# A change to a kernel

A Trainium2 kernel in raw Bass. Each change is traced through the code before it is run; then its result is given, and at the end why.

## The inputs

From the reference program:

~~~python
kernel_name = 'mk_vit_tower_d1_tok_img256_r4_30f2f9'
~~~

The reference program's inputs, by name, type and shape:

~~~text
x: float32 [4, 64, 64, 64]
L0_tok_qkv_w: float32 [192, 64]
L0_tok_qkv_b: float32 [192]
L0_tok_proj_w: float32 [64, 64]
L0_tok_proj_b: float32 [64]
L0_attn_W_dbc: float32 [64, 48]
L0_attn_W_dt: float32 [16, 64]
L0_attn_b_dt: float32 [64]
L0_attn_A_log: float32 [64, 16]
L0_attn_D: float32 [64]
L0_ffn_router_w: float32 [32, 64]
L0_ffn_router_b: float32 [32]
L0_ffn_W1: float32 [32, 64, 16]
L0_ffn_b1: float32 [32, 16]
L0_ffn_W2: float32 [32, 16, 64]
L0_ffn_b2: float32 [32, 64]
~~~

## The kernel

This version passes the check below. Parts that the changes do not touch are left out, as marked.

~~~python
from contextlib import ExitStack
import concourse.bass as bass
from concourse import mybir
F32 = mybir.dt.float32
I32 = mybir.dt.int32
BF16 = mybir.dt.bfloat16
ALU = mybir.AluOpType
ACT = mybir.ActivationFunctionType
AX = mybir.AxisListType
P = 128
C = 64
NH, HD = 8, 8
# ... lines 13 to 16 left out
SLOTS = BATCH * L // P
QUADS = SLOTS // 4
# ... lines 19 to 22 left out
NE, HID = 32, 16
# ... lines 24 to 28 left out
BLK = 504
# ... lines 30 to 32 left out
K_IDENT = 0
# ... lines 34 to 43 left out
def vit_layer(nc, x, qkv_w, qkv_b, proj_w, proj_b, w_dbc, w_dt, b_dt, a_log, d_skip,
              router_w, router_b, w1, b1, w2, b2, consts, out):
    ctx = ExitStack()
    with ctx:
        def sb(name, shape, dt=F32):
            return ctx.enter_context(nc.sbuf_tensor(name, shape, dt))
        def sem(name):
            return ctx.enter_context(nc.semaphore(name))
        psum = ctx.enter_context(nc.psum_tensor("psum", [P, 8, 512], F32))
        banks = [psum[:, i, :] for i in range(8)]
        kc = sb("kc", [P, K_END])
        h_all = sb("h_all", [P, SLOTS, C])
# ... lines 56 to 68 left out
        ident = kc[:, K_IDENT:K_IDENT + P]
# ... lines 70 to 74 left out
        moe = dict(w1x=sb("w1x", [P, NE, HID]), w2x=sb("w2x", [P, 4, C]), b1c=sb("b1c", [P, 4]),
                   b2p=sb("b2p", [96, C], BF16), b2r=sb("b2r", [96, C]), rw=sb("rw", [NE, 2, C]),
                   rwx=sb("rwx", [P, 2, NE]), rb_row=sb("rb_row", [P, NE]))
        with ExitStack() as stages:
# ... lines 79 to 111 left out
            x_turned, x_even, x_odd = sem("x_turned"), sem("x_even"), sem("x_odd")
# ... lines 113 to 115 left out
            xin = h_all[:, :, :]
            def copy_x(eng, op, n, *kind):
                rho, j, c4 = n // 8, n // 2 % 4, n % 2
                eng.wait_ge(x_turned, n + 1)
                bank = banks[4 + n % 4][:, :].rearrange("p (c a b) -> p c a b", c=4, a=32)
                for arr, r_step, c_step in ((xT, 8, 1), (xT_cols, 1, 8)):
                    at = j * WIN + rho * r_step + c4 * 4 * c_step
                    a = arr[:, at:at + 1]
                    dst = bass.AP(tensor=a.tensor, offset=a.offset,
# ... lines 125 to 135 left out
            with nc.Block() as block:
# ... lines 137 to 155 left out
                def _(act):
# ... lines 157 to 164 left out
                    for n in range(0, 16, 2):
                        copy_x(act, act.activation, n, ACT.Copy).then_inc(x_even, 1)
                    act.wait_ge(bias_ready, 1)
                    for m in range(32):
                        dst, psum_in, bias, scale = copy_qk(act, m, m % 2)
                        act.activation(dst, psum_in, ACT.Identity, bias=bias, scale=scale).then_inc(qk_act, 1)
# ... lines 171 to 174 left out
                def _(pool):
# ... lines 176 to 185 left out
                    for qk in range(2):
                        for eta in range(2):
# ... lines 188 to 198 left out
                            for w in range(2):
                                q = slice(64 * w, 64 * w + 64)
                                a, b = (rtmp[q, k].rearrange("p v (g n) -> p v g n", g=4) for k in range(2))
                                i = pool.tensor_tensor(rot[q, qk, eta, :, :, w, :], a, b, ALU.add)
# ... lines 203 to 216 left out
                def _(pe):
                    pe.wait_ge(kc_in, 16)
                    pe.wait_ge(w_in, 16 * 6)
                    pe.transpose(banks[2][:, 0:P], wraw[:, :, :], ident)
# ... lines 221 to 228 left out
                    for n in range(16):
# ... lines 230 to 233 left out
                        for c in range(4):
                            t0 = rho * SIDE + j * 16 + c4 * 8 + c * 2
                            t = pe.transpose(banks[4 + n % 4][:, c * P:c * P + P], xin[:, t0:t0 + 2, :], ident)
                        t.then_inc(x_turned, 1)
# ... lines 238 to 244 left out
                    for half in range(2):
                        if half == 1:
                            pe.wait_ge(scan_in, 16 * 9)
                            pe.transpose(banks[0][0:RANK, 0:P], wd[:, 0:RANK], ident).then_inc(wdt_turned, 1)
# ... lines 249 to 266 left out
                def _(dve):
# ... lines 268 to 286 left out
                    for qk in range(2):
# ... lines 288 to 293 left out
                        dve.tensor_tensor(rbias[:, qk, :], rbias[:, qk, :], rb_t[:, :], ALU.add).then_inc(prep, 1)
# ... lines 295 to 297 left out
                    for n in range(1, 16, 2):
# ... lines 299 to 302 left out
                        if n == 3:
                            dve.tensor_reduce(w_mean[:, :], banks[2][:, 3 * C:4 * C], AX.X, ALU.add, negate=True
# ... lines 305 to 308 left out
                        if n == 5:
                            dve.wait_ge(w_out_set, 1)
                            for r in range(2):
                                q = slice(64 * r, 64 * r + 64)
                                dve.scalar_tensor_tensor(w_out[q, r, C:P], w_mean[q, :].broadcast_to([C, C]), 1.0 / C,
                                                         banks[2][q, 3 * C:4 * C], ALU.mult, ALU.add
# ... lines 315 to 317 left out
                    dve.tensor_reduce(nmean[:, :], banks[3][:, 0:C], AX.X, ALU.add, negate=True).then_inc(mean_done, 1)
                    dve.wait_ge(mean_done, 1)
                    dve.scalar_tensor_tensor(bias_c[:, :], nmean[:, :].broadcast_to([P, C]), 1.0 / C, banks[3][:, 0:C],
                                             ALU.mult, ALU.add).then_inc(mean_done, 1)
                    for m in range(32):
                        dst, psum_in, bias, scale = copy_qk(dve, m, 1 - m % 2)
                        dve.tensor_scalar(dst, psum_in, scale, bias, ALU.mult, ALU.add).then_inc(qk_dve, 1)
# ... lines 325 to 334 left out
            t = dict(
                at, **moe, psum=psum, banks=banks, h_all=h_all, u_all=u_all, w_out=w_out, bias_c=bias_c, bias_col=bias_col,
# ... lines 337 to 340 left out
def fetch_qk(sp, t, i):
    qkT, raw, qk_staged = t["qkT"], t["raw"], t["qk_staged"]
    for eta in range(2):
        for g in range(4):
            a, b = 64 * eta + 16 * g, 32 * g + 16 * eta
            sp.dma_start(raw[b:b + 16, i % 2, :, :, :].rearrange("p q k s -> p q (k s)"),
                         qkT[a:a + 16, :, bass.ds(i * 256, 256)]).then_inc(qk_staged[i % 2], 16)
def fetch_x(sp, t, i):
    a = t["xT"][:, bass.ds(i * (2 * WIN) + i // 16 * (L // 2), L // 2 + 2 * WIN)]
    src = bass.AP(tensor=a.tensor, offset=a.offset, ap=[list(a.ap[0]), [L // 2, 2], [1, 2 * WIN]],
# ... lines 351 to 361 left out
def attention(t, sem, take):
    kc, h_all, xT, qkT, u_all, banks, psum = (t[n] for n in ("kc", "h_all", "xT", "qkT", "u_all", "banks", "psum"))
    w_v, w_out, bias_c = t["w_v"], t["w_out"], t["bias_c"]
    ident = kc[:, K_IDENT:K_IDENT + P]
# ... lines 366 to 370 left out
    o_t = take([P, 2 * P])
# ... lines 372 to 377 left out
    xh = take([P, 4, C])
# ... lines 379 to 384 left out
    inv_done, o_done, proj_done = sem("inv_done"), sem("o_done"), sem("proj_done")
    o_turned, o_copied = sem("o_turned"), sem("o_copied")
    h_done, xc_done, xc_biased = sem("h_done"), sem("xc_done"), sem("xc_biased")
    sq_done, ssum_done, var_done = sem("sq_done"), sem("ssum_done"), sem("var_done")
    rstd_done, xh_done = sem("rstd_done"), sem("xh_done")
    u_turned, u_copied = sem("u_turned"), sem("u_copied")
    LAST = QUADS + 3
    def steps(eng, body, ahead):
        for i in range(-2, LAST + 1):
            ahead(i)
            body(i, i % 2)
    def live(i, lag):
        return 0 <= i - lag < QUADS
    def first(i, lag=0):
        return i - lag <= 0
# ... lines 400 to 409 left out
    def run_pool(pool, ahead):
        pool.memset(mhalf[:, :], -0.5).then_inc(power_set, 1)
        pool.wait_ge(power_set, 1)
        def body(i, par):
            if live(i, 3):
# ... lines 415 to 417 left out
                if not first(i, 3):
                    pool.wait_ge(u_turned, i - 3)
                pool.tensor_tensor(xh[:, :, :], xc[:, 1 - par, :, :],
                                   rstd[:, :].unsqueeze(2).broadcast_to([P, 4, C]), ALU.mult
                                   ).then_inc(xh_done, 1)
            if live(i, 2):
                pool.wait_ge(xc_done, i - 1)
                pool.tensor_tensor(xc[:, par, :, :], xc[:, par, :, :],
                                   bias_c[:, :].unsqueeze(1).broadcast_to([P, 4, C]), ALU.add).then_inc(xc_biased, 1)
                pool.wait_ge(xc_biased, i - 1)
                if not first(i, 2):
# ... lines 429 to 436 left out
    def run_pe(pe, ahead):
        pe.wait_ge(ones_set, 2)
        def scores(i):
            pe.wait_ge(k_masked, i + 1)
            pe.wait_ge(q_masked, i + 1)
            if not first(i):
# ... lines 443 to 451 left out
        def turn(i, f):
            pe.wait_ge(prob_done, i * 2 + (f + 1))
            for half in range(2):
                if f == 0 and half == 1:
                    pe.wait_ge(v_copied, i * 2 + 2)
                if not (first(i) and f == 0):
                    pe.wait_ge(prob_t_done, i * 4 + (2 * f + half - 1))
                for n in range(4):
                    at = half * 8 + n * 2
                    m = pe.transpose(banks[4 + half][:, n * P:n * P + P], prob[:, f, at:at + 2, :], ident)
                m.then_inc(turned, 1)
        def products(i, par, f):
            pe.wait_ge(prob_t_done, i * 4 + (2 * f + 2))
            if f == 0:
                pe.wait_ge(v_copied, i * 2 + 2)
                if not first(i):
                    pe.wait_ge(o_done, i)
# ... lines 469 to 479 left out
        def turn_o(i):
            pe.wait_ge(o_done, i + 1)
            if not first(i):
                pe.wait_ge(h_done, i)
                pe.wait_ge(xc_done, i)
            for p in range(2):
                m = pe.transpose(banks[7][:, p * P:p * P + P].rearrange("p (r w c) -> p w r c", w=2, c=8),
                                 o_st[:, 16 * p:16 * p + 16, :], ident)
            m.then_inc(o_turned, 1)
        def turn_u(i, now):
            pe.wait_ge(xh_done, i + 1)
            pe.wait_ge(o_done, min(now, QUADS))
            if now >= QUADS:
                pe.wait_ge(u_copied, i)
            for n in range(2):
                m = pe.transpose(banks[6][:, n * P:n * P + P], xh[:, 2 * n:2 * n + 2, :], ident)
            m.then_inc(u_turned, 1)
        def values(i):
            pe.wait_ge(x_staged, i * 16 + 16)
            if not first(i):
# ... lines 500 to 506 left out
        def project(i):
            pe.wait_ge(o_copied, i + 1)
            for p in range(2):
                m = pe.matmul(banks[7][:, p * 2 * P:p * 2 * P + 2 * P], o_t[:, p * P:p * P + P],
# ... lines 511 to 531 left out
    def run_act(act, ahead, amid):
# ... lines 533 to 535 left out
        def copy_t(i, f):
            for half in range(2):
                act.wait_ge(turned, i * 4 + (2 * f + half + 1))
                if half == 0 and not first(i):
                    act.wait_ge(pv_done, i * 4 + (2 * f - 2))
                act.activation(prob_t[:, f, 4 * half:4 * half + 4, :].rearrange("p j q -> p (j q)"),
                               banks[4 + half][:, :], ACT.Copy).then_inc(prob_t_done, 1)
        def copy_v(i, par):
            act.wait_ge(v_done, i * 2 + 2)
            if not first(i, 1):
                act.wait_ge(pv_done, i * 4 - 4)
            for e in range(2):
                q = slice(64 * e, 64 * e + 64)
                dst = v_st[q, par, :, :, :, 9 * e:9 * e + 8].rearrange("p s w n d -> p (s w n) d")
                act.activation(dst, banks[5][q, 0:256].rearrange("p (s d) -> p s d", d=HD), ACT.Copy
                               ).then_inc(v_copied, 1)
        def copy_o(i):
            act.wait_ge(o_turned, i + 1)
            if not first(i):
                act.wait_ge(proj_done, i)
            act.activation(o_t[:, :], banks[7][:, 0:2 * P], ACT.Copy).then_inc(o_copied, 1)
        projected = banks[7].rearrange("p (s o d) -> p s o d", s=4, o=2)
        act.wait_ge(ones_set, 2)
        def body(i, par):
            if live(i, 4):
# ... lines 561 to 563 left out
                act.activation(raster(u_all, at), banks[6][:, 0:256].rearrange(
                    "p (k r x) -> p k r x", k=2, r=8), ACT.Copy).then_inc(u_copied, 1)
# ... lines 566 to 575 left out
            if live(i, 1):
                act.wait_ge(proj_done, i)
                if not first(i, 2):
                    act.wait_ge(xh_done, i - 2)
                act.activation(xc[:, 1 - par, :, :], projected[:, :, 1, :], ACT.Copy).then_inc(xc_done, 1)
                act.activation(h_all[:, bass.ds(i * 4 - 4, 4), :], projected[:, :, 0, :], ACT.Copy
                               ).then_inc(h_done, 1)
        steps(act, body, ahead)
    def run_dve(dve, ahead):
        def lower(i, f):
# ... lines 586 to 589 left out
            if not first(i):
# ... lines 591 to 594 left out
        def normalise(i):
# ... lines 596 to 599 left out
            if not first(i):
                dve.wait_ge(o_turned, i)
            dve.tensor_tensor(o_st[:, :, :], pv[:, :, 0:HD], inv[:, :].unsqueeze(2).broadcast_to([P, 32, HD]), ALU.mult
                              ).then_inc(o_done, 1)
        def body(i, par):
# ... lines 605 to 609 left out
            if live(i, 2):
                dve.wait_ge(sq_done, i - 1)
                dve.tensor_reduce(ssum[:, :], sq[:, :, :], AX.X, ALU.add).then_inc(ssum_done, 1)
                dve.wait_ge(ssum_done, i - 1)
                dve.tensor_scalar(var[:, :], ssum[:, :], 1.0 / C, LN_EPS, ALU.mult, ALU.add
# ... lines 615 to 618 left out
def raster(arr, at):
    a = arr[:, bass.ds(at, 7 * SIDE + 32)]
    return bass.AP(tensor=a.tensor, offset=a.offset, ap=[list(a.ap[0]), [16, 2], [SIDE, 8], [1, 16]],
# ... lines 622 to 635 left out
def both_stages(nc, ctx, t, work, moe):
    router_w, router_b, w1, b1, w2, b2 = moe
    w1x, w2x, b1c, b2p, b2r, rwx, rb_row, rw = (
        t[n] for n in ("w1x", "w2x", "b1c", "b2p", "b2r", "rwx", "rb_row", "rw"))
    kc, psum, u, y, du, later, w_delta, wd, b_col, d_col, bias_col, a_neg = (
        t[n] for n in ("kc", "psum", "u", "y", "du", "later", "w_delta", "wd", "b_col", "d_col", "bias_col", "a_neg"))
    ident = kc[:, K_IDENT:K_IDENT + P]
    def sb(name, shape, dt=F32):
        return ctx.enter_context(nc.sbuf_tensor(name, shape, dt))
# ... lines 645 to 650 left out
    STEP = 1024
# ... lines 652 to 659 left out
    RING = 3
# ... lines 661 to 715 left out
    def rest(eng, mine, some, start, full, near, none=lambda states: None):
        with eng.If(some > 0):
            with eng.Fori(SLOW, NS) as n:
                start(n)
                is_far = eng.value_load(alive_n[0:1, bass.ds(n, 1)], min_val=0, max_val=P)
                is_near = eng.value_load(alive_n[0:1, bass.ds(n + NS, 1)], min_val=0, max_val=P)
# ... lines 722 to 732 left out
    with nc.Block() as block:
        @block.sync
        def _(sp):
            def ahead(i):
# ... lines 737 to 740 left out
                if 5 <= i < 9:
                    g = i - 5
                    sp.dma_start(b1c[:, g:g + 1], b1[8 * g:8 * g + 8, :].rearrange("e (h o) -> (e h) o", o=1)
# ... lines 744 to 754 left out
        def _(pe):
            def z(k):
                pe.wait_ge(u_copied, QUADS if CHUNK[k][0] else QUADS // 2)
# ... lines 758 to 770 left out
            def ahead(i):
                if i == QUADS - 1:
                    pe.wait_ge(low_done, 2 * QUADS)
                    z(0)
                if i == QUADS:
                    z(1)
                if i == QUADS + 2:
# ... lines 778 to 813 left out
            def accumulate():
                pe.wait_ge(tail_prod, 4)
                for n in range(NS):
                    m = pe.matmul(psum[:, 7, 0:P], ident, tail_a[:, n * P:n * P + P], start=(n == 0), stop=(n == NS - 1))
# ... lines 818 to 847 left out
        def _(act):
            def below(k):
                act.wait_ge(z_done, k + 1)
                b = Z_BANK[k]
                act.activation(tmp(k), psum[:, b:b + 2, :].rearrange("p b n -> p (b n)"), ACT.Relu,
                               bias=knee_b[:, 0:1], scale=-1.0).then_inc(below_done, 1)
            def grown(k):
                act.wait_ge(below_done, k + 1)
                act.activation(tmp(k), tmp(k), ACT.Exp, scale=-1.0, bias=knee[:, 0:1]).then_inc(e_done, 1)
            def logged(k):
                act.wait_ge(e_done, k + 1)
                act.activation(tmp(k), tmp(k), ACT.Ln, bias=1.0).then_inc(ln_done, 1)
            def ahead(i):
                if i == QUADS:
                    logged(0)
                if i == QUADS + 1:
                    grown(1)
                if i == QUADS + 3:
                    below(2)
                    grown(2)
            def amid(i):
                if i == QUADS - 1:
                    act.wait_ge(knee_set, 2)
                    for par in range(2):
                        act.wait_ge(qk_staged[par], QUADS // 2 * 128)
                    below(0)
                    grown(0)
                if i == QUADS:
                    below(1)
                if i == QUADS + 1:
# ... lines 878 to 885 left out
            for m in range(2):
# ... lines 887 to 890 left out
                act.activation(tail_b[:, k], tail_a[:, k], ACT.Ln, bias=eps[:, 0:1]).then_inc(tail_ln, 1)
# ... lines 892 to 907 left out
            def logarithm(q, r):
# ... lines 909 to 913 left out
                act.activation(log_cum, cums[r], ACT.Ln, bias=eps[:, 0:1]).then_inc(lnc_done, 1)
# ... lines 915 to 938 left out
            def skipped(k):
                act.activation(block_of(y, k), block_of(u, k), ACT.Identity, bias=bias_col[:, 0:1], scale=d_col[:, 0:1]).then_inc(y_set, 1)
# ... lines 941 to 971 left out
        def _(pool):
            def ahead(i):
# ... lines 974 to 991 left out
                pool.tensor_copy(b2p[:, :], b2r[:, :]).then_inc(b2_split, 1)
                pool.wait_ge(b2_split, 1)
                done = 1
                for j in range(1, 3):
                    for k in range(j, 3):
                        q = slice(32 * k, 32 * k + 32)
                        pool.tensor_tensor(b2r[q, :], b2r[q, :], b2p[q, :], ALU.subtract).then_inc(b2_split, 1)
                        done += 1
                        pool.wait_ge(b2_split, done)
                        pool.tensor_copy(b2p[q, :], b2r[q, :]).then_inc(b2_split, 1)
# ... lines 1002 to 1004 left out
            for par in range(2):
                pool.wait_ge(qk_staged[par], QUADS // 2 * 128)
            pool.memset(later[:, L - 1:L], 0.0).then_inc(last_set, 1)
            pool.memset(later[:, 2 * L - 1:2 * L], 0.0).then_inc(last_set, 1)
            def wide_c():
                pool.wait_ge(u_copied, QUADS)
# ... lines 1011 to 1048 left out
            def add(q, blk):
# ... lines 1050 to 1053 left out
                pool.tensor_tensor(block_of(y, blk), block_of(y, blk), ratio, ALU.add).then_inc(y_added, 1)
# ... lines 1055 to 1059 left out
            with pool.If(alive_of[0][0] > 0):
                duc(0, 0, 0)
                for k in range(BLOCKS - 1):
                    duc(k + 1, k + 1, (k + 1) % RING)
                    add(k, k)
# ... lines 1065 to 1074 left out
            def kept_back():
                with pool.If(alive_of[0][1] > 0):
                    add(BLOCKS - 1, BLOCKS - 1)
            with pool.If(alive_of[1][0] > 0):
                duc(BLOCKS, 0, BLOCKS % RING)
                kept_back()
                for k in range(BLOCKS - 1):
                    duc(BLOCKS + k + 1, k + 1, (BLOCKS + k + 1) % RING)
                    add(BLOCKS + k, k)
                add(2 * BLOCKS - 1, BLOCKS - 1)
            with pool.Else():
                with pool.If(alive_of[1][1] > 0):
                    duc(BLOCKS, BLOCKS - 1, BLOCKS % RING)
                    kept_back()
                    add(BLOCKS, BLOCKS - 1)
# ... lines 1090 to 1094 left out
            def start(n):
# ... lines 1096 to 1098 left out
                pool.tensor_copy(a_n[:, :], a_neg[:, bass.ds(n, 1)]).then_inc(rep_staged, 1)
                pool.wait_ge(rep_staged, n * 5 + 1)
                for w, at in ((w_b[0], RANK), (w_c[0], RANK + NS)):
                    for b in range(2):
                        q = slice(64 * b, 64 * b + 64)
                        pool.tensor_copy(w[q, q], wd[q, bass.ds(n + at, 1)].to_broadcast([64, 64])
                                         ).then_inc(rep_staged, 1)
                pool.wait_ge(rep_staged, n * 5 + 5)
            def full(n):
                for k in range(BLOCKS):
                    duc(n * BLOCKS + k, k, k % RING)
                    add(n * BLOCKS + k, k)
            def near(n):
                duc(n * BLOCKS + (BLOCKS - 1), BLOCKS - 1, (BLOCKS - 1) % RING)
                add(n * BLOCKS + (BLOCKS - 1), BLOCKS - 1)
# ... lines 1114 to 1116 left out
        def _(dve):
            dve.memset(knee[:, :], KNEE).then_inc(knee_set, 1)
            dve.memset(rwx[:, :, :], 0.0).then_inc(rwx_zeroed, 1)
            dve.tensor_scalar(knee_b[:, :], b_col[:, :], -1.0, KNEE, ALU.mult, ALU.add).then_inc(knee_set, 1)
            def delta(k):
                dve.wait_ge(ln_done, k + 1)
                if k == 0:
                    dve.wait_ge(x_staged, QUADS * 16)
                b = Z_BANK[k]
                dve.scalar_tensor_tensor(du[:, part(k)], psum[:, b:b + 2, :].rearrange("p b n -> p (b n)"), b_col[:, 0:1],
                                         tmp(k), ALU.add, ALU.max).then_inc(delta_done, 1)
            def suffix(k):
# ... lines 1129 to 1132 left out
                first = 0.0
                if CHUNK[k][1] < 3:
                    dve.wait_ge(suffix_done, ahead_of(k) + 1)
                    first = later[:, chunk(k) + STEP - 1:chunk(k) + STEP]
                dve.tensor_tensor_scan(backwards(later, at - 1, n), unit.to_broadcast([P, n]), backwards(du, at, n),
                                       first, ALU.mult, ALU.add).then_inc(suffix_done, 1)
# ... lines 1139 to 1143 left out
            def tail_run(j):
                dve.wait_ge(tail_term, j + 1)
                for at in (j * PIECE, j * PIECE + 2 * P):
                    m = dve.tensor_tensor_scan(tail_a[:, at:at + 2 * P], segments, tail_a[:, at:at + 2 * P], 0.0,
                                               ALU.mult, ALU.add)
# ... lines 1149 to 1154 left out
            def ahead(i):
                if i == QUADS:
                    dve.wait_ge(prob_t_done, 4 * QUADS)
# ... lines 1158 to 1161 left out
                    for par in range(2):
                        dve.wait_ge(qk_staged[par], QUADS // 2 * 128)
# ... lines 1164 to 1174 left out
            dve.tensor_scalar(carried, u_tail, d_col[:, 0:1], bias_col[:, 0:1], ALU.mult, ALU.add).then_inc(tail_y, 1)
            low, decay = psum[:, 4, 8:10], psum[:, 4, 16:16 + 2 * NS].rearrange("p (m n) -> p m n", m=2)
            dve.wait_ge(suffix_done, 4)
            for m, last in enumerate((L - TAIL - BLK - 1, L - TAIL - 1)):
# ... lines 1179 to 1213 left out
            def body(q, r, fresh):
# ... lines 1215 to 1219 left out
                for half in range(HALVES):
                    first = 0.0 if fresh else cums[(r - 1) % RING][:, half, BLK - 1:BLK]
                    m = dve.tensor_tensor_scan(a[:, half, :], unit.to_broadcast([P, BLK]), a[:, half, :],
                                               first, ALU.mult, ALU.add)
# ... lines 1224 to 1236 left out
            def carry(n, r):
                dve.wait_ge(tail_y, n * 2 + 1)
                for half in range(HALVES):
                    g = tail_b[:, n * P + half * TAIL:n * P + half * TAIL + TAIL] if isinstance(n, int) else (
                        tail_b[:, bass.ds(n * P + half * TAIL, TAIL)])
                    dve.scalar_tensor_tensor(carried[:, half, :], g, cums[r][:, half, BLK - 1:BLK], carried[:, half, :],
                                             ALU.mult, ALU.add).then_inc(tail_y, 1)
            mine = (term_done, sum_done, ratio_done, out_done)
            alive_of, some = flags(dve)
            dve.wait_ge(tail_gain, 4)
            with dve.If(alive_of[0][0] > 0):
                whole(0)
                carry(0, (BLOCKS - 1) % RING)
            with dve.Else():
                with dve.If(alive_of[0][1] > 0):
                    skip(dve, mine, 0, BLOCKS - 1)
                    body(BLOCKS - 1, (BLOCKS - 1) % RING, True)
                    carry(0, (BLOCKS - 1) % RING)
                with dve.Else():
                    skip(dve, mine, 0, BLOCKS)
                    dve.sem_inc(tail_y, 2)
            with dve.If(alive_of[1][0] > 0):
                whole(BLOCKS)
                carry(1, (2 * BLOCKS - 1) % RING)
            with dve.Else():
                with dve.If(alive_of[1][1] > 0):
                    body(BLOCKS, BLOCKS % RING, True)
                    carry(1, BLOCKS % RING)
                    skip(dve, mine, BLOCKS + 1, BLOCKS - 1)
                with dve.Else():
                    skip(dve, mine, BLOCKS, BLOCKS)
                    dve.sem_inc(tail_y, 2)
            def start(n):
                dve.wait_ge(rep_staged, n * 5 + 5)
            def full(n):
                whole(n * BLOCKS)
                carry(n, (BLOCKS - 1) % RING)
            def near(n):
                body(n * BLOCKS + (BLOCKS - 1), (BLOCKS - 1) % RING, True)
                carry(n, (BLOCKS - 1) % RING)
            rest(dve, mine, some, start, full, near, lambda states: dve.sem_inc(tail_y, 2 * states))
            dve.wait_ge(tail_acc, 1)
            dve.wait_ge(tail_y, 2 * NS + 1)
            dve.tensor_copy(y_tail, carried).then_inc(y_tail_set, 1)
            dve.wait_ge(y_tail_set, 1)
            dve.tensor_tensor(y_tail, y_tail, psum[:, 7, 0:P].rearrange("p (a t) -> p a t", a=2), ALU.add
                              ).then_inc(y_tail_set, 1)
def backwards(arr, at, n):
    ap = arr[:, at + n - 1:at + n]
    return bass.AP(tensor=ap.tensor, offset=ap.offset, ap=[list(ap.ap[0]), [-1, n]])
def store_quad(eng, out, src, i, done):
    at = i // 2 * 512 + i % 2 * 32 + i // 16 * L
    flat = out.rearrange("b t d -> (b t) d")
    for k in range(2):
        for b2 in range(2):
            a = flat[bass.ds(at + (k * 16 + b2 * L), 1), :]
            dst = bass.AP(tensor=a.tensor, offset=a.offset, ap=[[SIDE * C, 8], [C, 16], [1, C]],
                          dep_tracking_offset=a.dep_tracking_offset)
            eng.dma_start(dst, src[:, 2 * k + b2, :]).then_inc(done, 16)
def experts(nc, ctx, t, out):
    kc, psum, y, h_all, w1x, w2x, b1c, b2p, rwx, rb_row = (
        t[n] for n in ("kc", "psum", "y", "h_all", "w1x", "w2x", "b1c", "b2p", "rwx", "rb_row"))
    ident = kc[:, K_IDENT:K_IDENT + P]
    def sb(name, shape, dt=F32):
        return ctx.enter_context(nc.sbuf_tensor(name, shape, dt))
    def sem(name):
        return ctx.enter_context(nc.semaphore(name))
    off = sb("off", [P, NE, HID], BF16)
    ident_b = sb("ident_b", [P, P], BF16)
    y_st = sb("y_st", [P, 2, P])
    h_seen = sb("h_seen", [P, 1])
    nsum = sb("m_nsum", [P, 4])
    xc = sb("m_xc", [P, 4, C])
    sq = sb("m_sq", [P, 4, C])
    ssum = sb("m_ssum", [P, 4])
    var = sb("m_var", [P, 4])
    mhalf = sb("m_mhalf", [P, 4])
    rstd = sb("m_rstd", [P, 4])
    xh = sb("m_xh", [P, 4, C])
    x_t = sb("x_t", [P, 2, 2, P])
    lg = sb("lg", [P, 4, NE])
    best = sb("best", [P, 4])
# ... lines 1319 to 1326 stand in the diff
    y_staged, y_turned, h_done = sem("y_staged"), sem("y_turned"), sem("m_h_done")
    nsum_done, xc_done, sq_done, ssum_done = sem("m_nsum_done"), sem("m_xc_done"), sem("m_sq_done"), sem("m_ssum_done")
    var_done, rstd_done, xh_done = sem("m_var_done"), sem("m_rstd_done"), sem("m_xh_done")
    x_turned, x_copied, logits_done, lg_done = sem("m_x_turned"), sem("m_x_copied"), sem("logits_done"), sem("lg_done")
    best_done, eq_done, rank_done, chosen = sem("best_done"), sem("eq_done"), sem("rank_done"), sem("chosen")
    mark_turned, mark_copied = sem("mark_turned"), sem("mark_copied")
    x_half = sem("x_half")
# ... lines 1334 to 1340 stand in the diff
    def steps(eng, body):
        for i in range(-2, LAST + 1):
            body(i)
    def live(i, lag):
        return not isinstance(i, int) or 0 <= i - lag < QUADS
    def first(i, lag=0):
        return isinstance(i, int) and i - lag <= 0
    with nc.Block() as block:
        @block.sync
        def _(sp):
            with sp.Fori(0, QUADS) as i:
                sp.wait_ge(out_made, i + 1)
                store_quad(sp, out, out_st[:, :, :], i, stored)
            sp.wait_ge(stored, QUADS * 64)
        @block.gpsimd
        def _(pool):
            pool.memset(mhalf[:, :], -0.5).then_inc(power_set, 1)
            pool.tensor_copy(ident_b[:, :], ident).then_inc(masks_set, 1)
            pool.tensor_scalar(off[:, :, :], kc[:, K_EYE:K_EYE + NE].unsqueeze(2).to_broadcast([P, NE, HID]),
                               1.0, BIG, ALU.subtract, ALU.mult).then_inc(masks_set, 1)
            pool.wait_ge(power_set, 1)
            def body(i):
                if not live(i, 0):
                    return
                pool.wait_ge(xc_done, i + 1)
                pool.tensor_tensor(sq[:, :, :], xc[:, :, :], xc[:, :, :], ALU.mult).then_inc(sq_done, 1)
                pool.wait_ge(var_done, i + 1)
                pool.tensor_tensor(rstd[:, :], var[:, :], mhalf[:, :], ALU.pow).then_inc(rstd_done, 1)
                pool.wait_ge(rstd_done, i + 1)
                if not first(i):
                    pool.wait_ge(x_turned, i)
                pool.tensor_tensor(xh[:, :, :], xc[:, :, :], rstd[:, :].unsqueeze(2).broadcast_to([P, 4, C]),
                                   ALU.mult).then_inc(xh_done, 1)
# ... lines 1374 to 1383 stand in the diff
                for c in range(2):
                    m = pe.matmul(psum[64 * c:64 * c + 64, HID_BANK[g], 256 * b:256 * b + 256],
                                  w1x[q, g * 8 + 4 * c:g * 8 + 4 * c + 4, :],
                                  x_t[q, i % 2, :, :].rearrange("p k t -> p (k t)"), start=start, stop=False,
# ... lines 1388 to 1399 stand in the diff
                    if not first(i, 2):
                        pe.wait_ge(mark_copied, i - 2)
                    for s in range(4):
                        m = pe.matmul(psum[0:96, 2, s % 2 * 256 + s // 2 * P:s % 2 * 256 + s // 2 * P + P],
# ... lines 1404 to 1434 stand in the diff
                if live(i, 1):
                    pe.wait_ge(x_copied, i)
                    for k in range(2):
                        m = pe.matmul(psum[:, 1, 256 + k * 2 * NE:256 + k * 2 * NE + 2 * NE], x_t[:, (i - 1) % 2, k, :],
                                      rwx[:, :, :], start=True, stop=True, skip_group_check=True)
# ... lines 1440 to 1457 stand in the diff
            steps(pe, body)
        @block.scalar
# ... lines 1460 to 1512 stand in the diff
                    dve.tensor_tensor(h, h, psum[:, 0, 0:256].rearrange("p (s d) -> p s d", s=4), ALU.add
                                      ).then_inc(h_done, 1)
                    dve.wait_ge(h_done, i + 2)
                    dve.memset(h_seen[:, :], 0.0)
                    dve.tensor_reduce(nsum[:, :], h, AX.X, ALU.add, negate=True).then_inc(nsum_done, 1)
                    dve.wait_ge(nsum_done, i + 2)
                    if not first(i, -1):
                        dve.wait_ge(xh_done, i + 1)
                    dve.scalar_tensor_tensor(xc[:, :, :], nsum[:, :].unsqueeze(2).broadcast_to([P, 4, C]),
                                             1.0 / C, h, ALU.mult, ALU.add).then_inc(xc_done, 1)
                if live(i, 1):
                    dve.wait_ge(logits_done, i)
                    dve.tensor_tensor(lg[:, :, :], psum[:, 1, 256:256 + 4 * NE].rearrange("p (s e) -> p s e", s=4),
                                      rb_row[:, :].unsqueeze(1).broadcast_to([P, 4, NE]), ALU.add).then_inc(lg_done, 1)
                    dve.wait_ge(lg_done, i)
                    dve.tensor_reduce(best[:, :], lg[:, :, :], AX.X, ALU.max).then_inc(best_done, 1)
                    dve.wait_ge(best_done, i * 2 - 1)
                    dve.tensor_tensor(rank[:, :, :], lg[:, :, :], best[:, :].unsqueeze(2).broadcast_to([P, 4, NE]),
                                      ALU.is_equal).then_inc(eq_done, 1)
                    dve.wait_ge(eq_done, i)
                    dve.tensor_tensor(rank[:, :, :], rank[:, :, :],
                                      kc[:, K_REV:K_REV + NE].unsqueeze(1).broadcast_to([P, 4, NE]), ALU.mult
                                      ).then_inc(rank_done, 1)
                    dve.wait_ge(rank_done, i)
                    dve.tensor_reduce(best_rank[:, :], rank[:, :, :], AX.X, ALU.max).then_inc(best_done, 1)
                    dve.wait_ge(best_done, i * 2)
                    if not first(i, 1):
                        dve.wait_ge(mark_turned, i - 1)
# ... lines 1541 to 1546 stand in the diff
                    dve.wait_ge(ssum_done, i + 2)
                    dve.tensor_scalar(var[:, :], ssum[:, :], 1.0 / C, LN_EPS, ALU.mult, ALU.add
                                      ).then_inc(var_done, 1)
            steps(dve, body)
_INS = ['x', 'L0_tok_qkv_w', 'L0_tok_qkv_b', 'L0_tok_proj_w', 'L0_tok_proj_b', 'L0_attn_W_dbc',
        'L0_attn_W_dt', 'L0_attn_b_dt', 'L0_attn_A_log', 'L0_attn_D', 'L0_ffn_router_w',
        'L0_ffn_router_b', 'L0_ffn_W1', 'L0_ffn_b1', 'L0_ffn_W2', 'L0_ffn_b2']
def constants():
    import numpy as np
    k = np.zeros((P, K_END), np.float32)
    k[:, K_IDENT:K_IDENT + P] = np.eye(P)
    p = np.arange(P)
    d = p % 4
    c = (p // 16 % 4 * 2 + p % 8 // 4) * 8 + p // 64 * 4 + d
    k[c, K_PERM + p] = 1.0
    k[C + (c ^ 1), K_PERM + p] = 1.0
    freq = (1.0 / 10000.0 ** (np.arange(0, 4, 2, dtype=np.float32) / 4)).astype(np.float32)
    ang = np.arange(8, dtype=np.float32)[:, None] * freq
    cos, sin = np.cos(ang).astype(np.float32), np.sin(ang).astype(np.float32)
    cos4 = np.repeat(cos, 2, axis=1)
    sin4 = np.stack([-sin, sin], axis=-1).reshape(8, 4)
    k[:, K_COSC:K_COSC + 8] = cos4[:, d].T
    k[:, K_SINC:K_SINC + 8] = sin4[:, d].T
    k[:, K_COSR:K_COSR + 32] = cos4.reshape(-1)
    k[:, K_SINR:K_SINR + 32] = sin4.reshape(-1)
    k[p, K_HEAD + p % 8 // 4] = 1.0
    k[:, K_REV:K_REV + NE] = NE - np.arange(NE)
    k[p, K_EYE + p % NE] = 1.0
    for w in range(2):
        k[:, K_WIN + w] = p // 8 % 2 == w
    return k
def kernel(**inputs):
    import numpy as np
    import concourse.bacc as bacc
    from concourse.bass_utils import run_bass_kernel_spmd
    nc = bacc.Bacc("TRN2", target_bir_lowering=False, num_devices=1)
    arrays, args = {}, []
    for name in _INS:
        a = np.ascontiguousarray(inputs[name])
        arrays[f"in_{name}"] = a
        args.append(nc.dram_tensor(f"in_{name}", a.shape, mybir.dt.from_np(a.dtype), kind="ExternalInput").ap())
    arrays["constants"] = constants()
    args.append(nc.dram_tensor("constants", (P, K_END), F32, kind="ExternalInput").ap())
    args.append(nc.dram_tensor("out_0", (BATCH, L, C), F32, kind="ExternalOutput").ap())
    vit_layer(nc, *args)
    r = run_bass_kernel_spmd(nc, [arrays], core_ids=[0])
    return r.results[0]["out_0"]
~~~

## The check

Each version is built for the chip and then run in the instruction-level simulator with its race detector on. The run must end, and the outputs must be finite and agree with the reference within bounds. A version can fail by a data race, a semaphore race, a deadlock, NaN or inf, wrong values, a read of memory that it has not written, or a refusal by the build. The simulator fills memory that was never written with NaN and refuses most reads of bytes that still belong to an earlier tile.

## Change 1, to the kernel above

~~~diff
--- before.py
+++ after.py
@@ -1319,8 +1319,8 @@
     rank = sb("rank", [P, 4, NE])
     best_rank = sb("best_rank", [P, 4])
     mark = sb("mark", [P, 4, 3, NE], BF16)
-    mark_t = sb("mark_t", [96, 2, 2 * P], BF16)
-    hid = sb("hid", [P, 4, 4 * P])
+    mark_t = sb("mark_t", [96, 2, 2, 2 * P], BF16)
+    hid = sb("hid", [P, 2, 4, 4 * P])
     o_t = sb("m_o_t", [P, 2, P])
     out_st = sb("out_st", [P, 4, C])
     power_set, masks_set = sem("m_power_set"), sem("masks_set")
@@ -1334,7 +1334,7 @@
     hid_done, relu_act, relu_dve = sem("hid_done"), sem("relu_act"), sem("relu_dve")
     o_done, o_copied, o_turned = sem("m_o_done"), sem("m_o_copied"), sem("m_o_turned")
     out_made, stored = sem("out_made"), sem("stored")
-    LAST = QUADS + 2
+    LAST = QUADS + 3
     HID_BANK = (4, 5, 7, 3)
     OUT_ORDER = (0, 2, 1, 3)
     X_PARTS = ((0, 0), (1, 1), (2, 0), (3, 1), (1, 0), (0, 1), (3, 0), (2, 1))
@@ -1374,10 +1374,10 @@
             steps(pool, body)
         @block.tensor
         def _(pe):
-            def mask(g):
+            def mask(i, g):
                 r = slice(32 * (g % 3), 32 * (g % 3) + 32)
                 pe.matmul(psum[:, HID_BANK[g], :], off[r, g * 8:g * 8 + 8, :],
-                          mark_t[r, :, :].rearrange("p b q -> p (b q)"), start=False, stop=True,
+                          mark_t[r, i % 2, :, :].rearrange("p b q -> p (b q)"), start=False, stop=True,
                           skip_group_check=True, tile_position=(32 * (g % 3), 0)).then_inc(hid_done, 1)
             def x_part(i, g, b, start):
                 q = slice(64 * b, 64 * b + 64)
@@ -1388,12 +1388,14 @@
                                   skip_group_check=True)
                     m.then_inc(x_half, 1)
             def body(i):
+                if live(i, 1):
+                    pe.wait_ge(xh_done, i)
+                    if not first(i, 1):
+                        pe.wait_ge(lg_done, i - 1)
+                    for n in range(2):
+                        m = pe.transpose(psum[:, 1, n * P:n * P + P], xh[:, 2 * n:2 * n + 2, :], ident)
+                    m.then_inc(x_turned, 1)
                 if live(i, 2):
-                    pe.wait_ge(x_copied, i - 1)
-                    for n, (g, b) in enumerate(X_PARTS):
-                        if n in (4, 6):
-                            pe.wait_ge(x_half, i * 16 - 32 + (n - 2) * 2)
-                        x_part(i - 2, g, b, n < 4)
                     if first(i, 2):
                         pe.wait_ge(masks_set, 1)
                     pe.wait_ge(chosen, i - 1)
@@ -1404,31 +1406,18 @@
                                       mark[:, s, :, :].rearrange("p j e -> p (j e)"), ident_b[:, :],
                                       start=True, stop=True, skip_group_check=True)
                     m.then_inc(mark_turned, 1)
-                if live(i, 3):
-                    pe.wait_ge(o_copied, i - 2)
+                if live(i, 4):
+                    pe.wait_ge(o_copied, i - 3)
                     pe.wait_ge(h_done, min(i + 1, QUADS))
                     for n in range(2):
                         m = pe.transpose(psum[:, 0, 256 + n * P:256 + n * P + P], o_t[:, n, :], ident)
                     m.then_inc(o_turned, 1)
-                if live(i, 1):
-                    pe.wait_ge(xh_done, i)
-                    if not first(i, 1):
-                        pe.wait_ge(lg_done, i - 1)
-                    for n in range(2):
-                        m = pe.transpose(psum[:, 1, n * P:n * P + P], xh[:, 2 * n:2 * n + 2, :], ident)
-                    m.then_inc(x_turned, 1)
-                if live(i, 2):
-                    if first(i, 2):
-                        pe.wait_ge(masks_set, 2)
-                    pe.wait_ge(mark_copied, i - 1)
-                    for g in range(4):
-                        mask(g)
                 if live(i, -1):
                     pe.wait_ge(y_staged, i + 2)
                     if not first(i, -1):
                         pe.wait_ge(h_done, i + 1)
-                    if live(i, 3):
-                        pe.wait_ge(out_made, i - 2)
+                    if live(i, 4):
+                        pe.wait_ge(out_made, i - 3)
                     for n in range(2):
                         m = pe.transpose(psum[:, 0, n * P:n * P + P], y_st[:, n, :], ident)
                     m.then_inc(y_turned, 1)
@@ -1440,18 +1429,29 @@
                     m.then_inc(logits_done, 1)
                 if live(i, 2):
                     if not first(i, 2):
-                        pe.wait_ge(o_copied, i - 2)
+                        pe.wait_ge(relu_act, i * 3 - 6)
+                        pe.wait_ge(relu_dve, i - 2)
+                    for n, (g, b) in enumerate(X_PARTS):
+                        if n in (4, 6):
+                            pe.wait_ge(x_half, i * 16 - 32 + (n - 2) * 2)
+                        x_part(i - 2, g, b, n < 4)
+                    if first(i, 2):
+                        pe.wait_ge(masks_set, 2)
+                    pe.wait_ge(mark_copied, i - 1)
+                    for g in range(4):
+                        mask(i - 2, g)
+                if live(i, 3):
+                    pe.wait_ge(relu_act, i * 3 - 6)
+                    pe.wait_ge(relu_dve, i - 2)
+                    if not first(i, 3):
+                        pe.wait_ge(o_copied, i - 3)
                     for b in range(2):
-                        pe.matmul(psum[64 * b:64 * b + 64, 6, 0:256], b2p[:, :], mark_t[:, b, :],
+                        pe.matmul(psum[64 * b:64 * b + 64, 6, 0:256], b2p[:, :], mark_t[:, (i - 3) % 2, b, :],
                                   start=True, stop=False, skip_group_check=True)
-                    for g in OUT_ORDER:
-                        if g == 2:
-                            pe.wait_ge(relu_dve, i - 1)
-                        else:
-                            pe.wait_ge(relu_act, i * 3 + (min(g, 2) - 5))
+                    for g in range(4):
                         for b in range(2):
                             m = pe.matmul(psum[64 * b:64 * b + 64, 6, 0:256], w2x[:, g, :],
-                                          hid[:, g, 256 * b:256 * b + 256], start=False, stop=(g == 3),
+                                          hid[:, (i - 3) % 2, g, 256 * b:256 * b + 256], start=False, stop=(g == 3),
                                           skip_group_check=True)
                             if g == 3:
                                 m.then_inc(o_done, 1)
@@ -1460,53 +1460,45 @@
         def _(act):
             def relu(i, g):
                 act.wait_ge(hid_done, i * 4 + (g - 7))
-                act.activation(hid[:, g, :], psum[:, HID_BANK[g], :], ACT.Relu, bias=b1c[:, g:g + 1]
+                act.activation(hid[:, i % 2, g, :], psum[:, HID_BANK[g], :], ACT.Relu, bias=b1c[:, g:g + 1]
                                ).then_inc(relu_act, 1)
             def stage_y(i):
                 act.activation(y_st[:, :, :].rearrange("p k (r x) -> p k r x", r=8),
                                raster(y, i // 2 * 512 + i % 2 * 32), ACT.Copy).then_inc(y_staged, 1)
             def body(i):
-                if live(i, 2):
-                    act.wait_ge(mark_turned, i - 1)
-                    act.activation(mark_t[:, :, :].rearrange("p b q -> p (b q)"), psum[0:96, 2, :], ACT.Copy
-                                   ).then_inc(mark_copied, 1)
+                if live(i, 4):
+                    act.wait_ge(o_done, i * 2 - 6)
+                    if not first(i, 4):
+                        act.wait_ge(o_turned, i - 4)
+                    act.activation(o_t[:, :, :].rearrange("p k t -> p (k t)"), psum[:, 6, 0:256], ACT.Copy
+                                   ).then_inc(o_copied, 1)
                 if live(i, 1):
                     act.wait_ge(x_turned, i)
                     act.activation(x_t[:, (i - 1) % 2, :, :].rearrange("p k t -> p (k t)"), psum[:, 1, 0:256], ACT.Copy
                                    ).then_inc(x_copied, 1)
                 if live(i, 2):
-                    if not first(i, 2):
-                        act.wait_ge(o_done, i * 2 - 4)
-                    relu(i, 0)
-                    relu(i, 1)
-                    relu(i, 3)
+                    act.wait_ge(mark_turned, i - 1)
+                    act.activation(mark_t[:, i % 2, :, :].rearrange("p b q -> p (b q)"), psum[0:96, 2, :], ACT.Copy
+                                   ).then_inc(mark_copied, 1)
                 if live(i, -2):
                     if i >= -1:
                         act.wait_ge(y_turned, i + 2)
                     stage_y(i + 2)
                 if live(i, 2):
-                    act.wait_ge(o_done, i * 2 - 2)
-                    if not first(i, 2):
-                        act.wait_ge(o_turned, i - 2)
-                    act.activation(o_t[:, :, :].rearrange("p k t -> p (k t)"), psum[:, 6, 0:256], ACT.Copy
-                                   ).then_inc(o_copied, 1)
+                    relu(i, 0)
+                    relu(i, 1)
+                    relu(i, 3)
             steps(act, body)
         @block.vector
         def _(dve):
             def body(i):
-                if live(i, 3):
-                    dve.wait_ge(o_turned, i - 2)
-                    if not first(i, 3):
-                        dve.wait_ge(stored, i * 64 - 192)
+                if live(i, 4):
+                    dve.wait_ge(o_turned, i - 3)
+                    if not first(i, 4):
+                        dve.wait_ge(stored, i * 64 - 256)
                     dve.scalar_tensor_tensor(out_st[:, :, :], psum[:, 0, 256:512].rearrange("p (s d) -> p s d", s=4),
-                                             0.0, h_all[:, bass.ds(i * 4 - 12, 4), :], ALU.max, ALU.add
+                                             0.0, h_all[:, bass.ds(i * 4 - 16, 4), :], ALU.max, ALU.add
                                              ).then_inc(out_made, 1)
-                if live(i, 2):
-                    dve.wait_ge(hid_done, i * 4 - 5)
-                    if not first(i, 2):
-                        dve.wait_ge(o_done, i * 2 - 4)
-                    dve.tensor_scalar(hid[:, 2, :], psum[:, HID_BANK[2], :], b1c[:, 2:3], 0.0, ALU.add, ALU.max
-                                      ).then_inc(relu_dve, 1)
                 if live(i, -1):
                     h = h_all[:, bass.ds(i * 4 + 4, 4), :]
                     dve.wait_ge(y_turned, i + 2)
@@ -1541,6 +1533,12 @@
                     dve.tensor_tensor(mark[:, :, :, :], rank[:, :, :].unsqueeze(2).broadcast_to([P, 4, 3, NE]),
                                       best_rank[:, :].unsqueeze(2).unsqueeze(3).broadcast_to([P, 4, 3, NE]), ALU.is_equal
                                       ).then_inc(chosen, 1)
+                if live(i, 2):
+                    dve.wait_ge(hid_done, i * 4 - 5)
+                    if not first(i, 3):
+                        dve.wait_ge(o_done, i * 2 - 6)
+                    dve.tensor_scalar(hid[:, i % 2, 2, :], psum[:, HID_BANK[2], :], b1c[:, 2:3], 0.0, ALU.add, ALU.max
+                                      ).then_inc(relu_dve, 1)
                 if live(i, -1):
                     dve.wait_ge(sq_done, i + 2)
                     dve.tensor_reduce(ssum[:, :], sq[:, :, :], AX.X, ALU.add).then_inc(ssum_done, 1)
~~~

### Trace

1. The diff, in order.
- `mark_t` becomes `[96, 2, 2, 2*P]` and `hid` becomes `[P, 2, 4, 4*P]`.
- `LAST` becomes `QUADS + 3`.
- `mask(i, g)` reads `mark_t[r, i % 2]`.
- PE: the xh transposes (bank 1, `x_turned`) move to the front, and the x_part block leaves the front.
- PE: the o_t transposes (bank 0, columns 256:512, `o_turned`) go from lag 3 to lag 4, and the `out_made` wait moves with them.
- PE: x_part and masks move late under `relu_act`/`relu_dve` waits. The second expert matmul (bank 6) goes to lag 3.
- ACT: the o copy goes to lag 4 at the front, x_t copy precedes the mark_t copy, relus come last.
- DVE: the output step goes to lag 4 (`stored`, `out_made`), and the relu of g=2 moves after `chosen`.

2. Sizes: `store_quad` uses `i // 16 * L` and 512 tokens per quad, which fits QUADS = 32. The numbers below use 32, so `LAST` = 35. `hid` grows by 8 KiB and `mark_t` by 1 KiB per partition. Other allocations are left out, so no total can be formed.

3. Is `mark_t` overwritten too early? ACT at i writes half `i % 2` for quad i-2. The previous owner is quad i-4, read last by the `b2p` matmuls in PE body i-1. ACT in the same body first waits `o_done >= i*2 - 6`. At i=4 that is 2, quad 0's count; at i=33 it is 60, quad 29's. Closed by that wait.

4. `hid[:, i % 2]`: the ACT relus follow the same `o_done` wait in the same body. DVE has its own, `if not first(i, 3): dve.wait_ge(o_done, i * 2 - 6)`, active from i=4. At i=2 and 3 the halves are fresh. The PE reader at lag 3 uses `(i - 3) % 2`, written in body i-1 with the same parity, and waits `relu_act >= 3i-6`, `relu_dve >= i-2`. At i=3 these are 3 and 1, exactly quad 0. At i=34 they are 96 and 32, the totals. Closed.

5. Hidden banks 4, 5, 7, 3: x_part for quad i-2 overwrites what quad i-3's relus read. The waits are `relu_act, i * 3 - 6` and `relu_dve, i - 2`; at i=3 they are 3 and 1. All four reads are over. The `x_half` thresholds are unchanged: at i=2, n=4 asks for 4, n=6 asks for 8, each n adding 2. Closed.

6. `x_t`: x_part(i-2) reads half `i % 2` in PE body i. ACT refills that half in body i+1 after `x_turned >= i+1`, incremented by a transpose issued after those x_parts. The Trainium skill's TensorE page says matmuls start and complete in program order. Closed. For bank 1, columns 0:256, the previous PE body waited on `x_copied`, and `lg_done >= i-1` covers DVE's read of the logits.

7. Bank 6: the matmuls of quad i-3 wait `o_copied >= i-3`, the copy of quad i-4. At i=4 that is 1. ACT makes it at the front of body 4, needing `o_done >= 2` from PE body 3. No loop of waits arises. `o_t` is refilled after `o_turned >= i-4`, quad i-5's transpose. Both close.

8. Deadlock, middle trip i=10:
- PE needs `xh_done` 10 (from the variance DVE finishes in body 9), `chosen` 9 (DVE body 9), `o_copied` 7 (ACT body 10, needing `o_done` 14 from PE body 9), and `h_done` 11 (DVE body 9).
- It issues `o_turned` 7, DVE answers with `out_made` 7, and PE issues `y_turned` 12.
- DVE then takes `logits_done` 10, raises `chosen` 10, and does the relu on `hid_done` 35; both counts it waits for here are from PE body 10.
- ACT needs `mark_turned` 9 and `y_turned` 12, then the relus.
No cycle appears, including at the end.

9. Bank 0, columns 256:512. PE body i writes quad i-4 there. The old content, quad i-5, is read by DVE in its body i-1, which raises `out_made` to i-4. Which wait makes PE see that read finished?
The explicit one is `if live(i, 4): pe.wait_ge(out_made, i - 3)`, but it sits inside `if live(i, -1)`, so it runs last at i=30, with value 27. At i=31 PE needs 27, which is covered.
At i=32 and 33 PE needs 28 and 29. The `chosen >= i-1` wait stands ahead of the o_t transposes in `live(i, 2)`. DVE raises `chosen` to 31 in body 31 after its output step, and to 32 in body 32 likewise. A DVE queue is strict FIFO but issue order is not completion. Here `chosen` is also preceded by a long chain of waits, and ACT/DVE complete behind the pipeline drain. Those two trips are treated as closed through `chosen`.

10. At i=34, `live(i, 2)` is false, so there is no `chosen` wait. PE body 34 begins with `live(i, 4)`: `o_copied >= 31`, `h_done >= 32`, then transposes of quad 30 into bank 0 columns 256:512. It needs `out_made >= 30`, quad 29, from DVE body 33. What has PE seen of DVE?
- body 33 waited `relu_dve >= 31`, which is DVE body 32's relu, and `chosen >= 32`, also body 32;
- `h_done >= 32` is from DVE body 30;
- `o_copied >= 31` comes from ACT body 34 after `o_done >= 62` and `o_turned >= 30`, both PE increments. ACT's earlier relus wait only on `hid_done`.
Nothing reaches DVE body 33. The `relu_dve >= 32` that would is issued later in body 34, in the `live(i, 3)` block.

11. Does another route order it? DVE body 33 waits `o_turned >= 30` and then `stored >= 33*64 - 256 = 1856`, the DMA store of quad 28. Only then does it read `psum[:, 0, 256:512]`. PE's path to body 34 does not pass through `stored`, so DVE can be waiting on that store while PE overwrites quad 29.
At i=35 the same happens: PE writes quad 31 after `o_copied >= 32`, having seen `relu_dve >= 32` from DVE body 33. Quad 30's read is in DVE body 34, behind its own store wait. Also unordered.

12. The old order did close this. The second matmul at lag 2 waited `relu_dve >= i-1` in body 33, a DVE relu that followed that body's output step. The diff loosens that threshold to `i - 2` and the step moved to lag 4, so the implicit cover is lost.

13. Ranking: steps 10 and 11 leave a PE write and a DVE read of the same PSUM columns without any order, in the last two trips. The Trainium skill's PSUM page also says TensorE writing and VectorE reading one bank and quadrant at once is a collision. Wrong values could follow, but the detector should report the unordered pair first. The forecast is a data race on bank 0.

Verdict before the run: it fails with a data race (chance of passing: 8 in 100).

### Result

The version failed with a data race.

~~~text
PsumBankConflict: PSUM bank conflict (core 0): PE WRITE(psum) and the earlier DVE READ(psum) both use PSUM bank 0, partitions 0-31, and nothing orders them: the earlier instruction is DVE instruction #875 and engine PE is only synchronized with DVE instructions through #874.
Prior Instruction I-11875 : DVE TensorScalarPtr wait:S[stored]>=1856 out=[dt.float32@out_st_set:[[256, 128], [1, 256]]] in=[dt.float32@psum_set+256:[[4096, 128], [1, 256]], 0, dt.float32@h_all_set+7424:[[8192, 128], [1, 256]]] op0=AluOpType.max reverse0=False op1=AluOpType.add reverse1=False apply_transpose=False is_tensor_scalar_addr=False is_scalar_tensor_tensor=True is_tensor_tensor_scan=False negate_second_output=False  update:S[out_made]++1
Current Instruction I-10397 :  PE Matmult wait:S[m_h_done]>=32 out=[dt.float32@psum_set+256:[[4096, 128], [1, 128]]] in=[dt.float32@kc_set:[[404, 128], [1, 128]], dt.float32@m_o_t_set:[[256, 128], [1, 128]]] start_tensor_calc=True stop_tensor_calc=True is_transpose=True tile_size=(128, 128) tile_position=(0, 0) 
~~~

## Trying a fix

Step 10 found it: DVE #875, carrying `stored>=1856`, reads bank 0 in body 33, while PE, under `m_h_done>=32` in body 34, is ordered only through #874. A repair must supply `out_made >= i - 4` before the `o_t` transposes, outside `live(i, -1)`; this also covers step 11's trip 35.

~~~diff
--- before.py
+++ after.py
@@ -1410,4 +1410,6 @@
                     pe.wait_ge(o_copied, i - 3)
                     pe.wait_ge(h_done, min(i + 1, QUADS))
+                    if not first(i, 4):
+                        pe.wait_ge(out_made, i - 4)
                     for n in range(2):
                         m = pe.transpose(psum[:, 0, 256 + n * P:256 + n * P + P], o_t[:, n, :], ident)
~~~

At i=34 PE now waits for `out_made` 30, raised by the read in DVE body 33; at i=35 it waits for 31, from body 34. Those reads need only `o_turned` 30 and 31, issued one PE body earlier, and stores of earlier quads, so no cycle of waits forms. No storage is added. The remaining risk is a fault hidden behind this one; the hidden banks, bank 6 and both doubled buffers check out by count. Chance of passing: 92 in 100.

The patched version passed the check.

The pass confirms that the reported conflict is gone and that no further fault shows in the check; the patched version was not run on a chip. The patch cures the fault. The new wait binds only at trips 34 and 35, since earlier trips already have the order it asks for, so it gives up no part of the change.

## Why change 1 failed

The rule that decides the case is on the Trainium skill's PSUM page: a TensorE write and a VectorE read in one bank and quadrant at once raise `PSUM_COLLISION`. The two sides therefore need a semaphore between them. Before the change, `pe.wait_ge(relu_dve, i - 1)` in body 33 asked for 32, a relu issued after that body's output step. A chip can be harmed too, because DVE may still be waiting on a store (not run).

The trace in hindsight. The forecast was right, and step 10 decided it.

Step 8 is false in "`xh_done` 10 (from the variance DVE finishes in body 9)". DVE body i brings `var_done` to i+2, so count 10 comes from body 8. The finding does not depend on it.

Step 9's "complete behind the pipeline drain" is a guess. The Trainium skill's VectorE page says that the DRAIN is not a data-visibility fence. The `chosen` increment itself, raised after the output step of the same DVE body, covers trips 32 and 33. The first report, at body 34, fits the checker accepting that cover.

Step 11's second pair, PE body 35 against DVE body 34, follows from the code but was not reported. The patched version orders it with `out_made >= 31`.

To carry over. When a software pipeline gains a stage, check each reuse of a buffer or a PSUM bank in the final drain trips: find which wait covers the last read once the `live(...)` guards around the usual waits have turned false, and whether a neighbour's wait that gave cover by accident has been loosened.
